# A change to a kernel

A Trainium2 kernel in raw Bass. Each change is traced through the code before it is run; then its result is given, and at the end why.

## The inputs

From the reference program:

~~~python
kernel_name = 'mk_xattn_ffn_d1_seqx_r8_8ed88a'
~~~

The reference program's inputs, by name, type and shape:

~~~text
x: float32 [8, 56, 128]
ctx_1024: float32 [8, 1500, 128]
L0_xattn_Wq: float32 [128, 1024]
L0_xattn_Wkv: float32 [128, 2048]
L0_xattn_Wo: float32 [1024, 128]
L0_xattn_g_in: float32 [128]
L0_xattn_g_out: float32 [128]
L0_xattn_null_kv: float32 [2, 64]
L0_ffn_w_gate: float32 [512, 128]
L0_ffn_w_up: float32 [512, 128]
L0_ffn_w_down: float32 [128, 512]
~~~

## The kernel

This version passes the check below. Parts that the changes do not touch are left out, as marked.

~~~python
from contextlib import ExitStack
import concourse.bass as bass
from concourse import mybir
ALU = mybir.AluOpType
ACT = mybir.ActivationFunctionType
AX = mybir.AxisListType
F32 = mybir.dt.float32
F32R = mybir.dt.float32r
BF16 = mybir.dt.bfloat16
P = 128
B, N, D = 8, 56, 128
M = 1500
H, DH = 16, 64
INNER = H * DH
FF = 512
PAIRS = H // 2
QT = P // H
TILES = N // QT
ROWS = TILES * P
CH, CR = 12, 125
BANK, BANKS = 500, 3
CB = CH // BANKS
NB = 2
GROUPS = B // NB
GR = NB * N
SLOTS = NB * TILES
AHEAD = 4
TA = 4
CA = TA * P
CBW = ROWS - CA
EPS = 1e-5
ROUND = 1.5 * 2.0 ** 23
SCALE = DH ** -0.5
START = [("copy", "wqT0", ("probsT", 0)), ("copy", "wqT1", ("probsT", 1)),
         ("copy", "wkT0", ("probsT", 2)), ("copy", "wkT1", ("probsT", 0)),
         ("copy", "wf0", ("probsT", 1)), ("copy", "wf1", ("probsT", 2)),
         ("copy", "wf2", ("probsT", 0)), ("copy", "wf3", ("probsT", 1)),
         ("split", "ct0", ("scores", 0)), ("split", "ct1", ("scores", 1)), ("split", "ct2", ("scores", 2)),
         ("read", "xT", ("attn", 0)), ("read", "wnk", ("side", 0)),
         ("split", "qk0", ("scores", 0)), ("read", "n0", ("attn", 0)),
         ("split", "qk1", ("scores", 1)), ("read", "n1", ("side", 0)),
         ("split", "qk2", ("scores", 2)), ("split", "qk3", ("scores", 0))]
VECTOR_ORDER = ("xT", "ct0", "ct1", "wnk", "ct2", "qk0", "n0", "qk1", "n1", "qk2", "qk3")
WARM = 12
N_START = len(START)
PREP = [(2, 0, "ct0"), (3, 0, "ct1"), (4, 0, "ct2"), (10, 0, "ct0"), (12, 0, "ct1"), (12, 1, "ct2")]
FOLD = [(8, 0, "qk0"), (8, 1, "qk1"), (9, 0, "qk2"), (9, 1, "qk3")]
FINISH = [(6, 1, "u0"), (7, 0, "u1"), (7, 1, "o"), (10, 1, "xt"), (11, 0, "gate"), (11, 1, "up"),
          (13, 0, "ht"), (13, 1, "down")]
WEIGHTS = [(4, 1, "wsum"), (5, 1, "wgT"), (6, 1, "wuT"), (7, 1, "wdT"), (10, 1, "nvoT"), (11, 0, "nvo")]
SPLIT = ("qk0", "qk1", "qk2", "qk3", "ct0", "ct1", "ct2")
EARLY = ("ct0", "ct1", "ct2", "qk0", "qk1", "qk2", "qk3", "xt")
HEADS = 4
POOL_OPS = 4
FINISH_OPS = 15
def steps_at(kind, u, place):
    steps = WEIGHTS if kind == "first" else FINISH
    if kind == "last":
        steps = steps + [x for x in PREP if x[0] < TILES]
    else:
        steps = steps + FOLD + PREP
    return [n for s, p, n in steps if (s, p) == (u, place)]
def steps_of(kind):
    return [n for u in range(SLOTS) for place in (0, 1) for n in steps_at(kind, u, place)]
N_FIRST, N_MIDDLE = len(steps_of("first")), len(steps_of("middle"))
N_SPLIT = len(PREP) + len(FOLD)
class Sides:
    def __init__(self, kind, g):
        self.n = self.split = 0
        self.base = 0 if kind == "first" else N_FIRST + N_MIDDLE * (g - 1)
        self.split_base = N_SPLIT * g
        if kind == "end":
            self.base = N_FIRST + N_MIDDLE * (GROUPS - 2) + len(steps_of("last"))
    def take(self, name):
        self.n += 1
        self.split += name in SPLIT
        return self.base + (self.n - 1), self.split_base + (self.split - 1)
def last_bank_at(v):
    return 2 * (v % AHEAD)
def wait(eng, semaphore, value):
    if isinstance(value, int) and value <= 0:
        return
    eng.wait_ge(semaphore, value)
def row(tensor, index):
    if isinstance(index, int):
        return tensor[0:GR, index, :]
    return tensor[0:GR, bass.ds(index, 1), :].rearrange("p a d -> p (a d)")
def build(nc, x, ctx, Wq, Wkv, Wo, g_in, g_out, null_kv, w_gate, w_up, w_down,
          identity, query_of, half_of, head_window, head_of, out):
    with ExitStack() as stack:
        def sb(name, shape, dt=F32):
            return stack.enter_context(nc.sbuf_tensor(name, shape, dt))
        def psum(name, shape, dt=F32):
            return stack.enter_context(nc.psum_tensor(name, shape, dt))
        def sem(name):
            return stack.enter_context(nc.semaphore(name))
        scores = psum("scores", [P, BANKS, 512])
        probsT = psum("probsT", [P, CH, P])
        attn = psum("attn", [P, 512])
        side = psum("side", [P, 512])
        side16 = side[:].bitcast(BF16)
        raw = sb("raw", [P, CH, D])
        ctx_hi = sb("ctx_hi", [P, 2, CH, D], F32R)
        ctx_lo = sb("ctx_lo", [P, 2, CH, D], F32R)
        ctxT_hi = sb("ctxT_hi", [P, 2, M], F32R)
        ctxT_lo = sb("ctxT_lo", [P, 2, M], F32R)
        qk_hi = sb("qk_hi", [P, 2, ROWS], F32R)
        qk_lo = sb("qk_lo", [P, 2, ROWS], F32R)
        qk_next = sb("qk_next", [P, ROWS])
        probs = sb("probs", [P, 2, M + 4])
        pT_hi = sb("pT_hi", [P, CH, ROWS], F32R)
        pT_lo = sb("pT_lo", [P, CH, ROWS], F32R)
        attnT = sb("attnT", [P, NB * ROWS])
        null_probs = sb("null_probs", [P, GROUPS * SLOTS])
        null_sel = sb("null_sel", [P, SLOTS, QT])
# ... lines 116 to 189 left out
        side_rounded = sem("side_rounded")
        side_tanh = sem("side_tanh")
        qk_stashed = sem("qk_stashed")
        qk_split = sem("qk_split")
        ctx_split = sem("ctx_split")
        scores_ready = sem("scores_ready")
        maxima_found = sem("maxima_found")
        neg_max_ready = sem("neg_max_ready")
        exp_done = sem("exp_done")
        sum_found = sem("sum_found")
        inv_ready = sem("inv_ready")
        probs_ready = sem("probs_ready")
        probsT_ready = sem("probsT_ready")
        pT_hi_ready = sem("pT_hi_ready")
        pT_lo_ready = sem("pT_lo_ready")
        attn_ready = sem("attn_ready")
        attn_drained = sem("attn_drained")
        finish_step = sem("finish_step")
        weights_step = sem("weights_step")
        weights_quantised = sem("weights_quantised")
        rounding_asked = sem("rounding_asked")
        pool_step = sem("pool_step")
        scales_ready = sem("scales_ready")
        null_sel_ready = sem("null_sel_ready")
        rows_quantised = sem("rows_quantised")
        out_written = sem("out_written")
        x_rows = x.rearrange("b n d -> (b n) d")
        out_rows = out.rearrange("b n d -> (b n) d")
        ctx_v = ctx.rearrange("b (p c) d -> b p c d", c=CH)
        attn_by_head = attnT[:].rearrange("p (t e i h) -> p t e i h", e=2, i=QT, h=PAIRS)
        def by_head(a, e):
            return a.rearrange("p (t e i h) -> p e h t i", e=2, i=QT, h=PAIRS)[:, e]
        def bank_of(name):
            kind, k = name
            return {"probsT": probsT[:, 4 * k:4 * k + 4, :].rearrange("p c n -> p (c n)"),
                    "scores": scores[:, min(k, BANKS - 1), :], "attn": attn[:], "side": side[:]}[kind] \
                if kind != "probsT" else probsT[:].rearrange("p (k c) n -> p k (c n)", k=BANKS)[:, k]
        block = stack.enter_context(nc.Block())
        @block.sync
        def _(sp):
# ... lines 230 to 232 left out
            sp.dma_start(wk, Wkv[:, 0:INNER]).then_inc(wk_loaded, 16)
            sp.dma_start(raw[0:CR, :, :], ctx_v[0]).then_inc(ctx_loaded, 16)
            sp.dma_start(gin[:], g_in.rearrange("(d a) -> d a", a=1)).then_inc(small_loaded, 16)
            for e in range(2):
# ... lines 237 to 241 left out
            def load(batch, transposed, count):
                sp.wait_ge(ctx_split, 2 * batch)
                sp.wait_ge(transposed, count)
                src = ctx_v[batch] if isinstance(batch, int) else \
                    ctx_v[bass.ds(batch, 1)].rearrange("a p c d -> p (a c) d")
                sp.dma_start(raw[0:CR, :, :], src).then_inc(ctx_loaded, 16)
            def store(group, kind):
                down = Sides(kind, group + 1).base + \
                    (steps_of(kind).index("down") if kind != "end" else len(FINISH) - 1)
                sp.wait_ge(side_drained, down + 1)
                dst = out_rows[GR * group:GR * group + GR, :] if isinstance(group, int) else \
                    out_rows[bass.ds(group * GR, GR), :]
                sp.dma_start(dst, result[0:GR, :]).then_inc(out_written, 16)
# ... lines 255 to 279 left out
        LATE = 16 * 9
        SMALL = 16 * 6
        @block.gpsimd
        def _(pool):
            def root(cols, count):
                pool.wait_ge(root_asked, count)
                pool.tensor_tensor(rstd[0:GR, 0:cols], ve[0:GR, 0:cols], minus_half[0:GR, 0:cols],
                                   ALU.pow).then_inc(root_done, 1)
            def split_low(batch, par):
                pool.wait_ge(ctx_split, 2 * batch + 1)
                pool.tensor_tensor(ctx_lo[0:CR, par, :, :], raw[0:CR, :, :], ctx_hi[0:CR, par, :, :].bitcast(F32),
                                   ALU.subtract).then_inc(ctx_split, 1)
            def split_low_qk(g):
                pool.wait_ge(qk_split, 2 * g + 1)
                pool.tensor_tensor(qk_lo[:, 1, :], qk_next[:], qk_hi[:, 1, :].bitcast(F32), ALU.subtract
                                   ).then_inc(qk_split, 1)
            def normalise(g, u):
                s, par = SLOTS * g + u, u % 2
                pool.wait_ge(inv_ready, s + 1)
                inv = inv_sum[:, par:par + 1]
                null_out = null_probs[:, s:s + 1] if isinstance(s, int) else null_probs[:, bass.ds(s, 1)]
                pool.tensor_tensor(null_out, probs[:, par, M:M + 1], inv, ALU.mult).then_inc(probs_ready, 1)
                pool.tensor_scalar(probs[:, par, 0:M], probs[:, par, 0:M], inv, 1.0, ALU.mult, ALU.mult
                                   ).then_inc(probs_ready, 1)
            def group(kind, g):
                for u in range(SLOTS):
                    j, v = divmod(u, TILES)
                    if kind != "first" and u in (8, 9):
                        root(1, 2 + 2 * (g - 1) + (u - 8) + 1)
                    if kind != "first" and u == 9:
                        round_rows(g - 1)
                    if kind != "first" and u == 12:
                        round_hidden(g - 1)
                    normalise(g, u)
                    if kind != "first" and u == 9:
                        scales(g - 1)
                    if u == 1:
                        split_low_qk(g)
                    if v == TILES - 1 and not (kind == "last" and j == NB - 1):
                        split_low(NB * g + j + 1, (j + 1) % 2)
            def carry():
                pool.tensor_tensor(f[0:GR, 14:15], minus_half[0:GR, 0:1], minus_half[0:GR, 0:1], ALU.mult)
            def round_rows(grp):
# ... lines 323 to 330 left out
                carry()
                pool.tensor_scalar(yq[0:GR, :], z[0:GR, :], ROUND, 1.0, ALU.subtract, ALU.mult
                                   ).then_inc(rows_quantised, 1)
            def scales(grp):
                pool.tensor_scalar(f[0:GR, 4:5], wmean[0:GR, 0:1], f[0:GR, 7:8], 0.5, ALU.mult, ALU.mult
                                   ).then_inc(pool_step, 1)
                pool.wait_ge(pool_step, POOL_OPS * grp + 3)
                carry()
                pool.tensor_scalar(f[0:GR, 5:6], wmean[0:GR, 1:2], f[0:GR, 7:8], f[0:GR, 4:5],
                                   ALU.mult, ALU.mult).then_inc(scales_ready, 1)
            def round_hidden(grp):
                pool.wait_ge(rounding_asked, 2 * grp + 2)
                carry()
                pool.tensor_scalar(hidden, hidden, f[0:GR, 3:4], ROUND, ALU.mult, ALU.add).then_inc(pool_step, 1)
                pool.wait_ge(pool_step, POOL_OPS * grp + 4)
                carry()
                pool.tensor_scalar(ff_q[0:GR, :], hidden, ROUND, 1.0, ALU.subtract, ALU.mult
                                   ).then_inc(rows_quantised, 1)
            pool.memset(minus_half[:], -0.5).then_inc(constants_set, 1)
# ... lines 350 to 353 left out
            split_low(0, 0)
            group("first", 0)
            with pool.Fori(1, GROUPS - 1) as g:
                group("middle", g)
            group("last", GROUPS - 1)
            root(1, 2 + 2 * (GROUPS - 1) + 1)
            root(1, 2 + 2 * (GROUPS - 1) + 2)
            round_rows(GROUPS - 1)
            scales(GROUPS - 1)
            round_hidden(GROUPS - 1)
        @block.scalar
        def _(act):
            def high_part(g, u):
                s = SLOTS * g + u - 2
                v, b = (u - 2) % TILES, NB * g + (u - 2) // TILES
                act.wait_ge(probsT_ready, s + 1)
                wait(act, attn_ready, 2 * (b - 1) + (1 if v < TA else 2))
                nc.scalar.copy(pT_hi[0:CR, :, v * P:(v + 1) * P], probsT[0:CR, :, :]).then_inc(pT_hi_ready, 1)
            def exps(g, u):
                s, par = SLOTS * g + u, u % 2
                act.wait_ge(neg_max_ready, s + 1)
                for k in range(BANKS):
                    n, at = (BANK + 1, last_bank_at(u % TILES)) if k == BANKS - 1 else (BANK, 0)
                    nc.scalar.activation(probs[:, par, k * BANK:k * BANK + n], scores[:, k, at:at + n], ACT.Exp,
                                         bias=neg_max[:, par:par + 1],
                                         accum_out=part_sum[:, par, k:k + 1]).then_inc(exp_done, 1)
            def round_qk(k, bank, rounded):
                e, h = k // 2, HEADS * (k % 2)
                src = bank[:, 0:HEADS * GR].rearrange("p (h j t i) -> p h j t i", h=HEADS, j=NB, i=QT)
                nc.scalar.copy(by_head(qk_next[:], e)[:, h:h + HEADS], src[:, :, 1]).then_inc(qk_stashed, 1)
                nc.scalar.copy(by_head(qk_hi[:, 0, :], e)[:, h:h + HEADS], src[:, :, 0]).then_inc(rounded, 1)
            def side_step(name, sides, g, par):
                n, r = sides.take(name)
                if name in ("o", "wsum", "nvoT", "nvo", "up", "down"):
                    return
                act.wait_ge(side_filled, n + 1)
                if name in ("ct0", "ct1", "ct2"):
                    k = int(name[2])
                    nc.scalar.copy(ctxT_hi[:, par, k * BANK:(k + 1) * BANK], side[:, 0:BANK]
                                   ).then_inc(side_rounded, 1)
                elif name[0:2] == "qk":
                    if name == "qk0":
                        act.wait_ge(qk_split, 2 * g + 2)
                    round_qk(int(name[2]), side, side_rounded)
                elif name in ("u0", "u1"):
                    k = int(name[1])
                    nc.scalar.copy(uT[:, 4 * k:4 * k + 4, :], side[:, 0:4 * GR].rearrange("p (h n) -> p h n", h=4)
                                   ).then_inc(side_drained, 1)
                elif name == "xt":
                    nc.scalar.copy(yqT[:, 0:GR], side16[:, 0:GR]).then_inc(side_drained, 1)
                elif name == "gate":
                    act.wait_ge(scales_ready, g)
                    nc.scalar.activation(hidden, side[0:GR, :], ACT.Tanh, scale=f[0:GR, 4:5]).then_inc(side_tanh, 1)
                elif name == "ht":
                    nc.scalar.copy(hqT[:, :, 0:GR], side16[:, 0:FF].rearrange("p (k n) -> p k n", n=P)[:, :, 0:GR]
                                   ).then_inc(side_drained, 1)
                elif name in ("wgT", "wuT", "wdT"):
                    dst = {"wgT": ff_gate, "wuT": ff_up, "wdT": ff_down}[name]
                    nc.scalar.copy(dst[:], side16[:, 0:FF]).then_inc(side_drained, 1)
            def drain_attn(g, u):
                j, v = divmod(u, TILES)
                b = NB * g + j - 1
                second = v == 5
                act.wait_ge(attn_ready, 2 * b + 1 + second)
                base = ROWS * ((j + 1) % 2)
                lo, hi = (CA, ROWS) if second else (0, CA)
                nc.scalar.copy(attnT[:, base + lo:base + hi], attn[:, 0:hi - lo]).then_inc(attn_drained, 1)
            def group(kind, g):
                sides = Sides(kind, g)
                for u in range(SLOTS):
                    j, v = divmod(u, TILES)
                    for name in steps_at(kind, u, 0):
                        side_step(name, sides, g, (j + 1) % 2)
                    if kind != "first" or u >= 2:
                        high_part(g, u)
                    for name in steps_at(kind, u, 1):
                        if name in EARLY:
                            side_step(name, sides, g, (j + 1) % 2)
                    exps(g, u)
                    for name in steps_at(kind, u, 1):
                        if name not in EARLY:
                            side_step(name, sides, g, (j + 1) % 2)
                    if v in (1, 5) and (kind != "first" or j == 1):
                        drain_attn(g, u)
            copied = [0]
            for n, (lane, name, bank) in enumerate(START):
                if lane == "read":
                    continue
                act.wait_ge(start_filled, n + 1)
                k = int(name[-1])
                if name[0:2] in ("wq", "wk"):
                    dst = wqT if name[1] == "q" else wkT
                    nc.scalar.copy(dst[:, 4 * k:4 * k + 4, :].rearrange("p h d -> p (h d)"), bank_of(bank)
                                   ).then_inc(start_copied, 1)
                elif name[0:2] == "wf":
                    if k == 0:
                        act.wait_ge(ctx_loaded, 16)
                        nc.scalar.copy(ctx_hi[0:CR, 0, :, :], raw[0:CR, :, :]).then_inc(ctx_split, 1)
                    nc.scalar.activation(fold[:, 4 * k:4 * k + 4, :].rearrange("p h d -> p (h d)"), bank_of(bank),
                                         ACT.Copy, scale=SCALE).then_inc(start_copied, 1)
                elif name[0:2] == "ct":
                    nc.scalar.copy(ctxT_hi[:, 0, k * BANK:(k + 1) * BANK], bank_of(bank)[:, 0:BANK]
                                   ).then_inc(start_rounded, 1)
                else:
                    round_qk(k, bank_of(bank), start_rounded)
            group("first", 0)
            with act.Fori(1, GROUPS - 1) as g:
                group("middle", g)
            group("last", GROUPS - 1)
            for u in (SLOTS, SLOTS + 1):
                high_part(GROUPS - 1, u)
            drain_attn(GROUPS - 1, SLOTS + 1)
            drain_attn(GROUPS - 1, SLOTS + 5)
            sides = Sides("end", GROUPS)
            for _, _, name in FINISH:
                side_step(name, sides, GROUPS, 0)
        @block.vector
        def _(dve):
            def max_banks(g, u):
                s, par = SLOTS * g + u, u % 2
                dve.wait_ge(scores_ready, 2 * s + 1)
                dve.tensor_reduce(part_max[:, par, 0:1], scores[:, 0:2, 0:BANK], AX.XY, ALU.max
                                  ).then_inc(maxima_found, 1)
            def max_last(g, u):
                s, par = SLOTS * g + u, u % 2
                dve.wait_ge(scores_ready, 2 * s + 2)
                at = last_bank_at(u % TILES)
                dve.tensor_reduce(part_max[:, par, 1:2], scores[:, 2, at:at + BANK + 1], AX.X, ALU.max
                                  ).then_inc(maxima_found, 1)
                dve.wait_ge(maxima_found, 2 * s + 2)
                dve.tensor_reduce(neg_max[:, par:par + 1], part_max[:, par, :], AX.X, ALU.max, negate=True
                                  ).then_inc(neg_max_ready, 1)
            def invert_sums(g, u):
                s, par = SLOTS * g + u, u % 2
                dve.wait_ge(exp_done, BANKS * (s + 1))
                dve.tensor_reduce(row_sum[:, par:par + 1], part_sum[:, par, :], AX.X, ALU.add).then_inc(sum_found, 1)
                dve.wait_ge(sum_found, s + 1)
                dve.reciprocal(inv_sum[:, par:par + 1], row_sum[:, par:par + 1]).then_inc(inv_ready, 1)
            def low_part(g, u):
                s, v = SLOTS * g + u - 2, (u - 2) % TILES
                dve.wait_ge(pT_hi_ready, s + 1)
                cols = slice(v * P, (v + 1) * P)
                dve.tensor_tensor(pT_lo[0:CR, :, cols], probsT[0:CR, :, :], pT_hi[0:CR, :, cols].bitcast(F32),
                                  ALU.subtract).then_inc(pT_lo_ready, 1)
            def split_high(batch, par):
                dve.wait_ge(ctx_loaded, 16 * (batch + 1))
                wait(dve, attn_ready, 2 * (batch - 1))
                dve.tensor_copy(ctx_hi[0:CR, par, :, :], raw[0:CR, :, :]).then_inc(ctx_split, 1)
            fin = [0, 0]
            def step(ins):
                fin[1] += 1
                ins.then_inc(finish_step, 1)
            def chain(ins):
                step(ins)
                dve.wait_ge(finish_step, FINISH_OPS * fin[0] + fin[1])
            def moments(src):
                chain(dve.bn_stats(stats[0:GR, 0, :], src))
                dve.memset(f[0:GR, 15:16], 0.0)
                chain(dve.bn_aggr(f[0:GR, 0:2], stats[0:GR, 0, :]))
                dve.tensor_scalar(ve[0:GR, 0:1], f[0:GR, 1:2], EPS, None, ALU.add).then_inc(root_asked, 1)
            def stable_norm(n):
                o = side[0:GR, 0:D]
                chain(dve.tensor_reduce(f[0:GR, 2:3], o, AX.X, ALU.max))
                chain(dve.reciprocal(f[0:GR, 3:4], f[0:GR, 2:3]))
                dve.tensor_scalar(z[0:GR, :], o, f[0:GR, 3:4], None, ALU.mult).then_inc(side_drained, 1)
            def norm_moments(n):
                dve.wait_ge(side_drained, n + 1)
                moments(z[0:GR, :])
            def residual(grp):
                chain(dve.scalar_tensor_tensor(z[0:GR, :], z[0:GR, :], f[0:GR, 0:1], gout[0:GR, :],
                                               ALU.subtract, ALU.mult))
                dve.wait_ge(root_done, 2 + 2 * grp + 1)
                chain(dve.scalar_tensor_tensor(x2[0:GR, :], z[0:GR, :], rstd[0:GR, 0:1], row(xin, grp),
                                               ALU.mult, ALU.add))
                moments(x2[0:GR, :])
            def centre():
                chain(dve.tensor_scalar(z[0:GR, :], x2[0:GR, :], f[0:GR, 0:1], None, ALU.subtract))
                chain(dve.tensor_reduce(f[0:GR, 2:3], z[0:GR, :], AX.X, ALU.max, apply_absolute_value=True))
            def quantise_rows(grp):
                dve.wait_ge(root_done, 2 + 2 * grp + 2)
                chain(dve.tensor_scalar(f[0:GR, 6:7], f[0:GR, 2:3], rstd[0:GR, 0:1], EPS, ALU.mult, ALU.max))
                chain(dve.tensor_scalar(f[0:GR, 7:8], f[0:GR, 6:7], 1.0 / 127.0, None, ALU.mult))
                dve.reciprocal(f[0:GR, 3:4], f[0:GR, 7:8]).then_inc(rounding_asked, 1)
            def hidden_size():
                chain(dve.tensor_reduce(f[0:GR, 2:3], hidden, AX.X, ALU.max, apply_absolute_value=True))
            def quantise_hidden():
                chain(dve.tensor_scalar(f[0:GR, 7:8], f[0:GR, 2:3], EPS, 1.0 / 127.0, ALU.max, ALU.mult))
                dve.reciprocal(f[0:GR, 3:4], f[0:GR, 7:8]).then_inc(rounding_asked, 1)
                step(dve.tensor_scalar(f[0:GR, 8:9], wmean[0:GR, 2:3], f[0:GR, 7:8], None, ALU.mult))
            def finish_between(u, grp, o_step):
                if u == 8:
                    norm_moments(o_step)
                elif u == 9:
                    centre()
                elif u == 12:
                    quantise_hidden()
            def finish_after(u, grp):
                if u == 8:
                    residual(grp)
                elif u == 9:
                    quantise_rows(grp)
                elif u == 11:
                    hidden_size()
            def low_ctxT(k, par, bank, drained):
                cols = slice(k * BANK, (k + 1) * BANK)
                dve.tensor_tensor(ctxT_lo[:, par, cols], bank[:, 0:BANK], ctxT_hi[:, par, cols].bitcast(F32),
                                  ALU.subtract).then_inc(drained, 1)
            def low_qk(k, bank, drained):
                e, h = k // 2, HEADS * (k % 2)
                src = bank[:, 0:HEADS * GR].rearrange("p (h j t i) -> p h j t i", h=HEADS, j=NB, i=QT)
                dve.tensor_tensor(by_head(qk_lo[:, 0, :], e)[:, h:h + HEADS], src[:, :, 0],
                                  by_head(qk_hi[:, 0, :], e)[:, h:h + HEADS].bitcast(F32), ALU.subtract
                                  ).then_inc(drained, 1)
            def split_high_qk(g):
                dve.wait_ge(qk_stashed, 4 * (g + 1))
                dve.tensor_copy(qk_hi[:, 1, :], qk_next[:]).then_inc(qk_split, 1)
            def side_step(name, sides, g, par):
                n, r = sides.take(name)
                grp = g - 1
                if name in SPLIT:
                    dve.wait_ge(side_rounded, r + 1)
                    if name[0] == "c":
                        low_ctxT(int(name[2]), par, side, side_drained)
                    else:
                        dve.wait_ge(qk_stashed, 4 * (g + 1) + int(name[2]) + 1)
                        low_qk(int(name[2]), side, side_drained)
                elif name == "wsum":
                    dve.wait_ge(side_filled, n + 1)
                    dve.tensor_scalar(wmean[:], side[:, 0:3], 1.0 / (FF * D), EPS, ALU.mult, ALU.max
                                      ).then_inc(side_drained, 1)
                    dve.wait_ge(side_drained, n + 1)
                    dve.reciprocal(wscale[:], wmean[:]).then_inc(weights_step, 1)
                    quantise_weights(0, None)
                elif name in ("wgT", "wuT"):
                    dve.wait_ge(side_filled, n + 1)
                    quantise_weights(1 if name == "wgT" else 2, n)
                elif name in ("nvoT", "nvo"):
                    dve.wait_ge(side_filled, n + 1)
                    dve.tensor_copy(nvo[:], side[:, 0:D]).then_inc(side_drained, 1)
                elif name == "u0":
                    dve.wait_ge(probs_ready, 2 * SLOTS * g)
                    cols = null_probs[:, SLOTS * grp:SLOTS * g] if isinstance(grp, int) else \
                        null_probs[:, bass.ds(grp * SLOTS, SLOTS)]
                    dve.tensor_tensor(null_sel[:], cols.unsqueeze(2).broadcast_to((P, SLOTS, QT)),
                                      sel[:].unsqueeze(1).broadcast_to((P, SLOTS, QT)), ALU.mult
                                      ).then_inc(null_sel_ready, 1)
                elif name == "o":
                    fin[0], fin[1] = grp, 0
                    dve.wait_ge(side_filled, n + 1)
                    stable_norm(n)
                elif name == "gate":
                    dve.wait_ge(side_tanh, grp + 1)
                    dve.scalar_tensor_tensor(hidden, hidden, 1.0, side[0:GR, :], ALU.add, ALU.mult
                                             ).then_inc(side_drained, 1)
                elif name == "up":
                    dve.wait_ge(side_filled, n + 1)
                    dve.scalar_tensor_tensor(hidden, hidden, f[0:GR, 5:6], side[0:GR, :], ALU.mult, ALU.mult
                                             ).then_inc(side_drained, 1)
                    dve.wait_ge(side_drained, n + 1)
                elif name == "down":
                    dve.wait_ge(side_filled, n + 1)
                    wait(dve, out_written, 16 * grp)
                    dve.wait_ge(finish_step, FINISH_OPS * grp + fin[1])
                    dve.scalar_tensor_tensor(result[0:GR, :], side[0:GR, 0:D], f[0:GR, 8:9], x2[0:GR, :],
                                             ALU.mult, ALU.add).then_inc(side_drained, 1)
            wst = [1]
            def weights_chain(ins):
                wst[0] += 1
                ins.then_inc(weights_step, 1)
            def sum_weights():
                dve.wait_ge(late_loaded, LATE)
                for k in range(3):
                    dve.tensor_reduce(wabs[:, k:k + 1], raw_ffn[:, k * FF:(k + 1) * FF], AX.X, ALU.add,
                                      apply_absolute_value=True).then_inc(weights_quantised, 1)
                dve.tensor_scalar(window, window, null_v[:, 0:1], None, ALU.mult).then_inc(weights_quantised, 1)
            def quantise_weights(k, n):
                w = raw_ffn[:, k * FF:(k + 1) * FF]
                dve.wait_ge(weights_step, 1)
                weights_chain(dve.tensor_scalar(w, w, wscale[:, k:k + 1], ROUND, ALU.mult, ALU.add))
                dve.wait_ge(weights_step, wst[0])
                weights_chain(dve.tensor_scalar(w, w, ROUND, 1.0, ALU.subtract, ALU.min))
                dve.wait_ge(weights_step, wst[0])
                dve.tensor_scalar(ff_q[:], w, -1.0, None, ALU.max).then_inc(weights_quantised, 1)
            def group(kind, g):
                sides = Sides(kind, g)
                o_step = sides.base + (steps_of(kind).index("o") if kind != "first" else 0)
                for u in range(SLOTS):
                    j, v = divmod(u, TILES)
                    max_banks(g, u)
                    for name in steps_at(kind, u, 0):
                        side_step(name, sides, g, (j + 1) % 2)
                    if kind != "first":
                        finish_between(u, g - 1, o_step)
                    max_last(g, u)
                    if "up" in steps_at(kind, u, 1):
                        side_step("up", sides, g, (j + 1) % 2)
                    if kind != "first" or u >= 2:
                        low_part(g, u)
                    for name in steps_at(kind, u, 1):
                        if name in SPLIT:
                            side_step(name, sides, g, (j + 1) % 2)
                    invert_sums(g, u)
                    if u == 1:
                        split_high_qk(g)
                    if v == TILES - 1 and not (kind == "last" and j == NB - 1):
                        split_high(NB * g + j + 1, (j + 1) % 2)
                    if kind == "first" and u == 3:
                        sum_weights()
                    for name in steps_at(kind, u, 1):
                        if name not in SPLIT and name != "up":
                            side_step(name, sides, g, (j + 1) % 2)
                    if kind != "first":
                        finish_after(u, g - 1)
            steps = [0]
            def start_chain(instructions):
                for ins in instructions:
                    steps[0] += 1
                    ins.then_inc(start_step, 1)
                dve.wait_ge(start_step, steps[0])
            def start_moments(src):
                start_chain([dve.bn_stats(stats[0:GR, k, :], src[0:GR, k, :]) for k in range(GROUPS)])
                start_chain([dve.bn_aggr(mv[0:GR, k, :], stats[0:GR, k, :]) for k in range(GROUPS)])
                dve.tensor_scalar(ve[0:GR, :], mv[0:GR, :, 1], EPS, None, ALU.add).then_inc(root_asked, 1)
# ... lines 677 to 679 left out
            start_chain([dve.tensor_scalar(xw[:, k, :], xin[0:GR, k, :], mv[0:GR, k, 0:1], rstd[0:GR, k:k + 1],
                                           ALU.subtract, ALU.mult) for k in range(GROUPS)])
            start_chain([dve.tensor_reduce(mxs[0:GR, :], xw, AX.X, ALU.max)])
            start_chain([dve.reciprocal(ve[0:GR, :], mxs[0:GR, :])])
# ... lines 684 to 691 left out
            for k in range(GROUPS):
                dve.tensor_scalar(xw[:, k, :], xw[:, k, :], mv[0:GR, k, 0:1], rstd[0:GR, k:k + 1],
                                  ALU.subtract, ALU.mult).then_inc(xn_ready, 1)
            names = [name for _, name, _ in START]
            for n in map(names.index, VECTOR_ORDER):
# ... lines 697 to 714 left out
                elif lane == "split":
                    k = int(name[-1])
                    dve.wait_ge(start_rounded, k + 1 if name[0] == "c" else 3 + k + 1)
                    if name[0] == "c":
                        low_ctxT(k, 0, src, start_split)
                    else:
                        dve.wait_ge(qk_stashed, k + 1)
                        low_qk(k, src, start_split)
            group("first", 0)
            with dve.Fori(1, GROUPS - 1) as g:
                group("middle", g)
# ... lines 726 to 741 left out
        def _(pe):
            def three_passes(out_ap, high, low, m_high, m_low, start, stop):
                nc.tensor.matmul(out_ap, high, m_high, start=start, stop=False)
                nc.tensor.matmul(out_ap, high, m_low, start=False, stop=False)
                return nc.tensor.matmul(out_ap, low, m_high, start=False, stop=stop)
            def score_banks(g, u, banks, prepared_at):
                j, v = divmod(u, TILES)
                s, par = SLOTS * g + u, j % 2
                if v == 0:
                    wait(pe, side_drained, prepared_at - (j == 0 and 0 in banks))
                    if j == 1 and 0 in banks:
                        pe.wait_ge(qk_split, 2 * g + 2)
                cols = slice(v * P, (v + 1) * P)
                for k in banks:
                    wait(pe, exp_done, BANKS * (s - 1) + k + 1)
                    keys = slice(k * BANK, (k + 1) * BANK)
                    at = last_bank_at(v) if k == BANKS - 1 else 0
                    if k == BANKS - 1 and at == 0:
                        n = min(AHEAD, TILES - v)
                        nc.tensor.matmul(scores[:, k, BANK:BANK + 2 * n - 1:2], ident[:],
                                         null_scores[:, s:s + n] if isinstance(s, int) else
                                         null_scores[:, bass.ds(s, n)], start=True, stop=True)
                    last = three_passes(scores[:, k, at:at + BANK], qk_hi[:, par, cols], qk_lo[:, par, cols],
                                        ctxT_hi[:, par, keys], ctxT_lo[:, par, keys], True, True)
                last.then_inc(scores_ready, 1)
            def transpose_probs(g, u):
                s, par = SLOTS * g + u - 2, u % 2
                pe.wait_ge(probs_ready, 2 * (s + 1))
                wait(pe, pT_lo_ready, s)
                for c in range(CH):
                    last = nc.tensor.transpose(probsT[0:CR, c, :], probs[:, par, c * CR:(c + 1) * CR], ident[:])
                last.then_inc(probsT_ready, 1)
            def probs_by_ctx(g, u):
                j, v = divmod(u, TILES)
                if v == TILES - 1:
                    b, jb, first, part, parts = NB * g + j, j, True, 0, 3
                elif v < 2:
                    b, jb, first, part, parts = NB * g + j - 1, j - 1, True, v + 1, 3
                else:
                    b, jb, first, part, parts = NB * g + j - 1, j - 1, False, v - 2, 4
                par = jb % 2
                lo, hi = (0, CA) if first else (CA, ROWS)
                if part == 0:
                    pe.wait_ge(pT_lo_ready, SLOTS * g + TILES * (j - (not first)) + (TA if first else TILES))
                    wait(pe, attn_drained, 2 * b + (not first))
                    pe.wait_ge(ctx_split, 2 * (b + 1))
                per = CH // parts
                for c in range(part * per, (part + 1) * per):
                    pairs = ((ctx_hi, pT_hi), (ctx_lo, pT_hi), (ctx_hi, pT_lo))
                    for i, (w, m) in enumerate(pairs):
                        last = nc.tensor.matmul(attn[:, 0:hi - lo], w[0:CR, par, c, :], m[0:CR, c, lo:hi],
                                                start=(c == 0 and i == 0), stop=(c == CH - 1 and i == 2))
                if part == parts - 1:
                    last.then_inc(attn_ready, 1)
            def transpose_ctx(k, bank):
                for i in range(CB):
                    last = nc.tensor.transpose(bank[:, i * CR:(i + 1) * CR], raw[0:CR, CB * k + i, :],
                                               ident[0:CR, 0:CR])
                return last
            def fold_queries(k, rows, bank):
                for i in range(HEADS):
                    last = nc.tensor.matmul(bank[:, i * GR:(i + 1) * GR], fold[:, HEADS * k + i, :], rows, start=True, stop=True)
                return last
            def side_step(name, sides, g, j):
                n, _ = sides.take(name)
                wait(pe, side_drained, n)
                if name in ("ct0", "ct1", "ct2"):
                    pe.wait_ge(ctx_loaded, 16 * (NB * g + j + 2))
                    last = transpose_ctx(int(name[2]), side)
                elif name[0:2] == "qk":
                    at = GR * (g + 1)
                    last = fold_queries(int(name[2]), xnT[:, at:at + GR] if isinstance(at, int) else
                                        xnT[:, bass.ds(at, GR)], side)
                elif name in ("u0", "u1"):
                    k = int(name[1])
                    if k == 0:
                        pe.wait_ge(attn_drained, 2 * NB * g)
                    for h in range(4 * k, 4 * k + 4):
                        for e in range(2):
                            last = nc.tensor.matmul(
                                side[e * DH:(e + 1) * DH, (h % 4) * GR:(h % 4 + 1) * GR],
                                wv[:, h * P + e * DH:h * P + (e + 1) * DH], attn_by_head[:, :, e, :, h],
                                start=True, stop=True)
                elif name == "o":
                    pe.wait_ge(null_sel_ready, g)
                    nc.tensor.matmul(side[0:GR, 0:D], null_sel[:].rearrange("p s i -> p (s i)"), nvo[:],
                                     start=True, stop=False)
                    for h in range(PAIRS):
                        last = nc.tensor.matmul(side[0:GR, 0:D], uT[:, h, :], wo[:, h, :],
                                                start=False, stop=(h == PAIRS - 1))
                elif name == "xt":
                    pe.wait_ge(rows_quantised, 2 * g - 1)
                    last = nc.tensor.transpose(side16[:, 0:GR], yq[0:GR, :], ident16[0:GR, 0:GR])
                elif name in ("gate", "up"):
                    w = ff_gate if name == "gate" else ff_up
                    last = nc.tensor.matmul(side[0:GR, :], yqT[:, 0:GR], w[:], start=True, stop=True)
                elif name == "ht":
                    pe.wait_ge(rows_quantised, 2 * g)
                    for k in range(FF // P):
                        last = nc.tensor.transpose(side16[:, k * P:k * P + GR], ff_q[0:GR, k * P:(k + 1) * P],
                                                   ident16[0:GR, 0:GR])
                elif name == "down":
                    for k in range(FF // P):
                        last = nc.tensor.matmul(side[0:GR, 0:D], hqT[:, k, 0:GR], ff_down[:, k * P:(k + 1) * P],
                                                start=(k == 0), stop=(k == FF // P - 1))
                elif name == "wsum":
                    pe.wait_ge(weights_quantised, 4)
                    last = nc.tensor.matmul(side[:, 0:3], ones[:], wabs[:], start=True, stop=True)
                elif name in ("wgT", "wuT", "wdT"):
                    pe.wait_ge(weights_quantised, 5 + ("wgT", "wuT", "wdT").index(name))
                    for k in range(FF // P):
                        last = nc.tensor.transpose(side16[:, k * P:(k + 1) * P], ff_q[:, k * P:(k + 1) * P],
                                                   ident16[:])
                elif name == "nvoT":
                    for h in range(PAIRS):
                        last = nc.tensor.matmul(side[:, 0:P], wo[:, h, :],
                                                window[:, :, PAIRS - 1 - h:2 * PAIRS - 1 - h],
                                                start=(h == 0), stop=(h == PAIRS - 1))
                elif name == "nvo":
                    last = nc.tensor.transpose(side[:, 0:D], nvo[:], ident[:])
                last.then_inc(side_filled, 1)
            def group(kind, g):
                sides = Sides(kind, g)
                prepared_at = sides.base
                for u in range(SLOTS):
                    j, v = divmod(u, TILES)
                    score_banks(g, u, (0, 1), prepared_at)
                    for name in steps_at(kind, u, 0):
                        side_step(name, sides, g, j)
                    if kind != "first" or u >= 2:
                        transpose_probs(g, u)
                    score_banks(g, u, (2,), prepared_at)
                    for name in steps_at(kind, u, 1):
                        side_step(name, sides, g, j)
                    if "ct2" in steps_at(kind, u, 0) + steps_at(kind, u, 1):
                        prepared_at = sides.base + sides.n
                    if kind != "first" or u >= TILES - 1:
                        probs_by_ctx(g, u)
            pe.wait_ge(constants_set, 2)
            for _ in range(WARM):
                nc.tensor.matmul(attn[:, 0:P], ones[:], ones[:], start=True, stop=True)
            lanes = {"copy": 0, "read": 0, "split": 0}
            for n, (lane, name, bank) in enumerate(START):
                done, banks = {"copy": (start_copied, 3), "read": (start_read, 2), "split": (start_split, 3)}[lane]
                wait(pe, done, lanes[lane] - banks + 1)
                lanes[lane] += 1
                out_bank = bank_of(bank)
                k = int(name[-1]) if name[-1].isdigit() else 0
                if name[0:3] in ("wqT", "wkT"):
                    w, loaded = (wq, wq_loaded) if name[1] == "q" else (wk, wk_loaded)
                    pe.wait_ge(loaded, 16)
                    if n == 0:
# ... lines 894 to 897 left out
                elif name[0:2] == "wf":
                    if k == 0:
                        pe.wait_ge(start_copied, 4)
                    for i in range(4):
                        e, hp = divmod(4 * k + i, PAIRS)
                        half = slice(e * DH, (e + 1) * DH)
                        last = nc.tensor.matmul(out_bank[:, i * P:(i + 1) * P], wqT[half, hp, :], wkT[half, hp, :],
                                                start=True, stop=True)
# ... lines 906 to 921 left out
                elif name == "n1":
                    pe.wait_ge(start_read, 3)
                    last = nc.tensor.matmul(out_bank[:, 0:GROUPS * GR], head_rows, n0, start=True, stop=True)
                else:
                    if k == 0:
                        pe.wait_ge(start_copied, 8)
                        pe.wait_ge(start_read, 1)
                    last = fold_queries(k, xnT[:, 0:GR], out_bank)
                last.then_inc(start_filled, 1)
            pe.wait_ge(start_split, 7)
            pe.wait_ge(start_read, 5)
            group("first", 0)
            with pe.Fori(1, GROUPS - 1) as g:
                group("middle", g)
            group("last", GROUPS - 1)
            for u in range(SLOTS, SLOTS + TILES - 1):
                if u < SLOTS + 2:
                    transpose_probs(GROUPS - 1, u)
                probs_by_ctx(GROUPS - 1, u)
            sides = Sides("end", GROUPS)
            for _, _, name in FINISH:
                side_step(name, sides, GROUPS, 0)
_INS = ["x", "ctx_1024", "L0_xattn_Wq", "L0_xattn_Wkv", "L0_xattn_Wo", "L0_xattn_g_in", "L0_xattn_g_out",
        "L0_xattn_null_kv", "L0_ffn_w_gate", "L0_ffn_w_up", "L0_ffn_w_down"]
def kernel(**inputs):
    import numpy as _np
    import concourse.bacc as _bacc
    from concourse import mybir as _mybir
    from concourse.bass_utils import run_bass_kernel_spmd as _run
    nc = _bacc.Bacc("TRN2", target_bir_lowering=False, num_devices=1)
    arrays = {n: _np.ascontiguousarray(inputs[n]) for n in _INS}
# ... lines 953 to 961 left out
    args = [nc.dram_tensor(f"in_{n}_dram", a.shape, _mybir.dt.from_np(a.dtype), kind="ExternalInput").ap()
            for n, a in arrays.items()]
    out = nc.dram_tensor("out_0_dram", (B, N, D), _mybir.dt.float32, kind="ExternalOutput").ap()
    build(nc, *args, out)
    got = _run(nc, [{f"in_{n}_dram": a for n, a in arrays.items()}], core_ids=[0])
    return got.results[0]["out_0_dram"]
~~~

## The check

Each version is built for the chip and then run in the instruction-level simulator with its race detector on. The run must end, and the outputs must be finite and agree with the reference within bounds. A version can fail by a data race, a semaphore race, a deadlock, NaN or inf, wrong values, a read of memory that it has not written, or a refusal by the build. The simulator fills memory that was never written with NaN and refuses most reads of bytes that still belong to an earlier tile.

## Change 1, to the kernel above

~~~diff
--- before.py
+++ after.py
@@ -25,9 +25,8 @@
 GR = NB * N
 SLOTS = NB * TILES
 AHEAD = 4
-TA = 4
-CA = TA * P
-CBW = ROWS - CA
+TA, TA_LAST = 3, 4
+LATE_C = 8
 EPS = 1e-5
 ROUND = 1.5 * 2.0 ** 23
 SCALE = DH ** -0.5
@@ -75,6 +74,9 @@
         self.n += 1
         self.split += name in SPLIT
         return self.base + (self.n - 1), self.split_base + (self.split - 1)
+def part_columns(kind, j, second):
+    at = P * (TA_LAST if kind == "last" and j == NB - 1 else TA)
+    return (at, ROWS) if second else (0, at)
 def last_bank_at(v):
     return 2 * (v % AHEAD)
 def wait(eng, semaphore, value):
@@ -199,6 +201,8 @@
         sum_found = sem("sum_found")
         inv_ready = sem("inv_ready")
         probs_ready = sem("probs_ready")
+        late_hi_ready = sem("late_hi_ready")
+        late_lo_ready = sem("late_lo_ready")
         probsT_ready = sem("probsT_ready")
         pT_hi_ready = sem("pT_hi_ready")
         pT_lo_ready = sem("pT_lo_ready")
@@ -367,8 +371,14 @@
                 s = SLOTS * g + u - 2
                 v, b = (u - 2) % TILES, NB * g + (u - 2) // TILES
                 act.wait_ge(probsT_ready, s + 1)
-                wait(act, attn_ready, 2 * (b - 1) + (1 if v < TA else 2))
-                nc.scalar.copy(pT_hi[0:CR, :, v * P:(v + 1) * P], probsT[0:CR, :, :]).then_inc(pT_hi_ready, 1)
+                wait(act, attn_ready, 2 * (b - 1) + (1 if v <= TA else 2))
+                c = LATE_C if v == TA else CH
+                nc.scalar.copy(pT_hi[0:CR, 0:c, v * P:(v + 1) * P], probsT[0:CR, 0:c, :]).then_inc(pT_hi_ready, 1)
+            def late_high(g, u):
+                b = NB * g + (u - 2) // TILES
+                wait(act, attn_ready, 2 * (b - 1) + 2)
+                nc.scalar.copy(pT_hi[0:CR, LATE_C:CH, TA * P:(TA + 1) * P], probsT[0:CR, LATE_C:CH, :]
+                               ).then_inc(late_hi_ready, 1)
             def exps(g, u):
                 s, par = SLOTS * g + u, u % 2
                 act.wait_ge(neg_max_ready, s + 1)
@@ -410,13 +420,13 @@
                 elif name in ("wgT", "wuT", "wdT"):
                     dst = {"wgT": ff_gate, "wuT": ff_up, "wdT": ff_down}[name]
                     nc.scalar.copy(dst[:], side16[:, 0:FF]).then_inc(side_drained, 1)
-            def drain_attn(g, u):
+            def drain_attn(kind, g, u):
                 j, v = divmod(u, TILES)
                 b = NB * g + j - 1
                 second = v == 5
                 act.wait_ge(attn_ready, 2 * b + 1 + second)
                 base = ROWS * ((j + 1) % 2)
-                lo, hi = (CA, ROWS) if second else (0, CA)
+                lo, hi = part_columns(kind if u >= SLOTS else "", (j + 1) % 2, second)
                 nc.scalar.copy(attnT[:, base + lo:base + hi], attn[:, 0:hi - lo]).then_inc(attn_drained, 1)
             def group(kind, g):
                 sides = Sides(kind, g)
@@ -433,8 +443,10 @@
                     for name in steps_at(kind, u, 1):
                         if name not in EARLY:
                             side_step(name, sides, g, (j + 1) % 2)
+                    if v == TA + 2:
+                        late_high(g, u)
                     if v in (1, 5) and (kind != "first" or j == 1):
-                        drain_attn(g, u)
+                        drain_attn(kind, g, u)
             copied = [0]
             for n, (lane, name, bank) in enumerate(START):
                 if lane == "read":
@@ -462,8 +474,8 @@
             group("last", GROUPS - 1)
             for u in (SLOTS, SLOTS + 1):
                 high_part(GROUPS - 1, u)
-            drain_attn(GROUPS - 1, SLOTS + 1)
-            drain_attn(GROUPS - 1, SLOTS + 5)
+            drain_attn("last", GROUPS - 1, SLOTS + 1)
+            drain_attn("last", GROUPS - 1, SLOTS + 5)
             sides = Sides("end", GROUPS)
             for _, _, name in FINISH:
                 side_step(name, sides, GROUPS, 0)
@@ -492,9 +504,15 @@
             def low_part(g, u):
                 s, v = SLOTS * g + u - 2, (u - 2) % TILES
                 dve.wait_ge(pT_hi_ready, s + 1)
+                c = LATE_C if v == TA else CH
                 cols = slice(v * P, (v + 1) * P)
-                dve.tensor_tensor(pT_lo[0:CR, :, cols], probsT[0:CR, :, :], pT_hi[0:CR, :, cols].bitcast(F32),
+                dve.tensor_tensor(pT_lo[0:CR, 0:c, cols], probsT[0:CR, 0:c, :], pT_hi[0:CR, 0:c, cols].bitcast(F32),
                                   ALU.subtract).then_inc(pT_lo_ready, 1)
+            def late_low(g, u):
+                dve.wait_ge(late_hi_ready, NB * g + (u - 2) // TILES + 1)
+                cols = slice(TA * P, (TA + 1) * P)
+                dve.tensor_tensor(pT_lo[0:CR, LATE_C:CH, cols], probsT[0:CR, LATE_C:CH, :],
+                                  pT_hi[0:CR, LATE_C:CH, cols].bitcast(F32), ALU.subtract).then_inc(late_lo_ready, 1)
             def split_high(batch, par):
                 dve.wait_ge(ctx_loaded, 16 * (batch + 1))
                 wait(dve, attn_ready, 2 * (batch - 1))
@@ -653,6 +671,8 @@
                         if name in SPLIT:
                             side_step(name, sides, g, (j + 1) % 2)
                     invert_sums(g, u)
+                    if v == TA + 2:
+                        late_low(g, u)
                     if u == 1:
                         split_high_qk(g)
                     if v == TILES - 1 and not (kind == "last" and j == NB - 1):
@@ -766,12 +786,15 @@
                 last.then_inc(scores_ready, 1)
             def transpose_probs(g, u):
                 s, par = SLOTS * g + u - 2, u % 2
+                j, v = divmod(u, TILES)
                 pe.wait_ge(probs_ready, 2 * (s + 1))
                 wait(pe, pT_lo_ready, s)
                 for c in range(CH):
+                    if c == LATE_C and v == TA + 3:
+                        pe.wait_ge(late_lo_ready, NB * g + j + 1)
                     last = nc.tensor.transpose(probsT[0:CR, c, :], probs[:, par, c * CR:(c + 1) * CR], ident[:])
                 last.then_inc(probsT_ready, 1)
-            def probs_by_ctx(g, u):
+            def probs_by_ctx(kind, g, u):
                 j, v = divmod(u, TILES)
                 if v == TILES - 1:
                     b, jb, first, part, parts = NB * g + j, j, True, 0, 3
@@ -780,9 +803,10 @@
                 else:
                     b, jb, first, part, parts = NB * g + j - 1, j - 1, False, v - 2, 4
                 par = jb % 2
-                lo, hi = (0, CA) if first else (CA, ROWS)
+                lo, hi = part_columns(kind if u >= SLOTS - 1 else "", jb % 2, not first)
+                tiles = hi // P
                 if part == 0:
-                    pe.wait_ge(pT_lo_ready, SLOTS * g + TILES * (j - (not first)) + (TA if first else TILES))
+                    pe.wait_ge(pT_lo_ready, SLOTS * g + TILES * (j - (not first)) + tiles)
                     wait(pe, attn_drained, 2 * b + (not first))
                     pe.wait_ge(ctx_split, 2 * (b + 1))
                 per = CH // parts
@@ -876,7 +900,7 @@
                     if "ct2" in steps_at(kind, u, 0) + steps_at(kind, u, 1):
                         prepared_at = sides.base + sides.n
                     if kind != "first" or u >= TILES - 1:
-                        probs_by_ctx(g, u)
+                        probs_by_ctx(kind, g, u)
             pe.wait_ge(constants_set, 2)
             for _ in range(WARM):
                 nc.tensor.matmul(attn[:, 0:P], ones[:], ones[:], start=True, stop=True)
@@ -937,7 +961,7 @@
             for u in range(SLOTS, SLOTS + TILES - 1):
                 if u < SLOTS + 2:
                     transpose_probs(GROUPS - 1, u)
-                probs_by_ctx(GROUPS - 1, u)
+                probs_by_ctx("last", GROUPS - 1, u)
             sides = Sides("end", GROUPS)
             for _, _, name in FINISH:
                 side_step(name, sides, GROUPS, 0)
~~~

### Trace

**Step 1. The hunks.**
- Constants: `TA=4`, `CA`, `CBW` become `TA, TA_LAST = 3, 4` and `LATE_C = 8`.
- `part_columns`: (0,384)/(384,896) normally, (0,512)/(512,896) for the last batch.
- Semaphores `late_hi_ready`, `late_lo_ready` are added.
- ACT `high_part`: `v <= TA` picks the weaker wait, and tile 3 copies only chunks 0–7. `late_high` copies chunks 8–11.
- ACT `drain_attn` takes `kind` and the new bounds. `late_high` is called at v==5, before the drain. The tail calls pass "last".
- DVE `low_part` is cut to 8 chunks for tile 3. `late_low` is called at v==5 after `invert_sums`.
- PE `transpose_probs` waits on `late_lo_ready` before chunk 8 at v==6.
- PE `probs_by_ctx` takes `kind`, the new bounds and `tiles = hi // P`.

**Step 2. Sizes.** QT=8, TILES=7, ROWS=896, SLOTS=14, GROUPS=4, so there are 8 batches. The widest part is 512 fp32 columns, 2048 bytes, exactly the `attn` bank, as the Trainium skill's PSUM page allows for one matmul. `start` is still set only at c=0, i=0 of each part, so the bank's bits are cleared at either width. `attn` has one open part at a time.

**Step 3. Do producer and drain agree on the split?** In `probs_by_ctx`, u ≤ 12 passes "" and gives 384. In group "last", u=13 has j=1, v=6, jb=1, so it gives 512. Tail u=14,15 have j=2, jb=1: first part, 512. u=16..19 give (512,896). The drains at u=15 and 19 compute (2+1)%2=1 with "last": 512 and 384 columns. In-loop drains at u<14 use "", and in the last group they drain batches 5 and 6, which PE computed at 384. In "middle", u=13 passes "middle", hence 384. The two sides match, and `attnT` columns 0..895 are filled for each batch.

**Step 4. Does tile 3 of batch b overwrite data that batch b-1's second part still reads?** That part now reads columns 384..895, tile 3 included, chunks 0–2, 3–5, 6–8, 9–11 at v=2,3,4,5. `high_part` for tile 3 runs at v=5 under `attn_ready >= 2(b-1)+1`, which covers the first part only. It also waits `probsT_ready >= s+1`, raised by the last transpose at v=5, issued after the v=4 matmuls (chunks 6–8). The tensor engine page states that matmuls start and complete in program order, and a PE transpose is a matmul. Chunks 0–8 are therefore finished when ACT writes 0–7. The concurrent v=5 matmuls read 9–11. Closed. `low_part` inherits the order through `pT_hi_ready`.

**Step 5. Chunks 8–11 of tile 3.** `late_high` waits `2*(b-1)+2`, the end of batch b-1's second part. Batch 0: value 0, skipped, nothing earlier. Batch 1 (u=12, 10//7=1): 2. Batch 7: 14. `late_low` follows `late_hi_ready >= b+1`, one increment per batch, so its `pT_lo` write has the same guard.

**Step 6. Tiles 0–2 and 4–6.** Tiles 0–2 write columns 0..383; batch b-1's first part read only those, ended by `2(b-1)+1`. Batch 7's wider first part has no successor. Tiles 4–6 wait for the second part. Closed.

**Step 7. `probsT` reuse.** PE at v=6 writes tile 4. Chunks 0–7 wait `pT_lo_ready >= s`, with s=4 at u=6: tile 3's `low_part` is the fourth increment. Chunks 8–11 wait `late_lo_ready >= NB*g+j+1`: 1 at u=6, 2 at u=13, 8 for batch 7. The `late_low` at u=5, 12 supplies exactly those, and it follows `late_high`. No earlier transpose falls between, since v=5's is tile 3 itself.

**Step 8. Bank collisions?** Each chunk is 512 bytes, so chunks 0–3, 4–7 and 8–11 occupy three separate banks. ACT's `late_high` reads the third bank while DVE's `low_part` may read the first two and PE may write the first two for tile 4. The cut at 8 falls on a bank boundary. `late_low` starts after `late_high`; ACT's next `probsT` read waits for the v=6 transposes, which wait for `late_low`. No engine pair shares a bank.

**Step 9. Are tile 3's late chunks present before use?** Batch 7's first part reads tile 3 from u=13 on, and its own wait asks only `pT_lo_ready` of 42+7+4=53, which omits late chunks. PE, however, executed `transpose_probs` at u=13 earlier in its queue, with the wait for 8 on `late_lo_ready`. That covers both `pT_hi` and `pT_lo`. Second parts of other batches start at the following v=2, after the same wait. For ordinary first parts, 3 tiles are needed and columns end at 384. Closed.

**Step 10. Deadlock, slot 5 in "first".** ACT: exps, then the `wgT` copy, then `late_high` with no wait on `attn_ready`. PE's `wgT` needs `weights_quantised` 5, raised by DVE at u=4 in `wsum`, before `late_low` at u=5. `wuT` at u=6 needs 6, raised after `late_low` at u=5. No cycle.

**Step 11. Deadlock, slot 12 and middle slots.** `late_high` waits for `attn_ready` from PE's v=5 `probs_by_ctx`. PE reaches it after the score banks and, at u=12, `ct2`; that needs `ct1` drained by DVE, which comes before its `late_low`. ACT handles `ct2` early, before `exps`. The v=5 `drain_attn` directly behind already waits for the same count. DVE `late_low` needs only ACT after `exps(u)`, whose `neg_max` DVE produced earlier. PE at v=6 then waits for DVE, whose chain ends in PE work of v=5. No cycle.

**Step 12. Counts and tail.** `late_*` have one producer, one waiter, 8 increments each. Tail transposes are at v=0,1, so no late wait. `attn_drained` still advances twice per batch. The tail's DVE lines are left out, but tile 3 of batch 7 is handled at u=12. Whether a left-out line names `CA` or `CBW` is not visible; every printed use was replaced.

**Step 13. Operands.** The new ACT copy and DVE subtract are 3-D patterns on partitions 0..124, PSUM read, SBUF write, with one PSUM input on DVE. `attnT` reuse is unchanged: `u0`/`u1` precede the matmuls whose `attn_ready` permits the next overwrite.

**Step 14. Weighing.** No fault was found. The riskiest access is the early write of tile 3's chunks 0–7 while the previous second part is open; `act.wait_ge(probsT_ready, s + 1)` closes it, with PE's in-order completion. The forecast is a pass.

Verdict before the run: it passes the check (chance of passing: 92 in 100).

### Result

The version passed the check.

## Why change 1 passed

A near version failed with a data race:

~~~text
PsumBankConflict: PSUM bank conflict (core 0): Activation READ(probsT) and the earlier DVE READ(probsT) both use PSUM bank 5, partitions 0-31, and nothing orders them: the earlier instruction is DVE instruction #91 and engine Activation is only synchronized with DVE instructions through #90.
Prior Instruction I-1207 : DVE TensorTensor wait:S[pT_hi_ready]>=4 out=[dt.float32r@pT_lo_set+384:[[10752, 125], [896, 9], [1, 128]]] in=[dt.float32@probsT_set:[[1536, 125], [1, 1152]], dt.float32@pT_hi_set+384:[[10752, 125], [896, 9], [1, 128]]] op=AluOpType.subtract  update:S[pT_lo_ready]++1
[cut]
~~~

From that version to this one:

~~~diff
--- before.py
+++ after.py
@@ -27,5 +27,5 @@
 AHEAD = 4
 TA, TA_LAST = 3, 4
-LATE_C = 9
+LATE_C = 8
 EPS = 1e-5
 ROUND = 1.5 * 2.0 ** 23
~~~

The easiest place to break is bank sharing between ACT and DVE in slot 5. `late_high` on ACT waits only for `attn_ready` (value 0 for batch 0, so skipped). Nothing orders it against DVE's `low_part` of tile 3, released by the same `pT_hi_ready` increment that precedes `late_high` on ACT.

`probsT` holds twelve chunks of 128 fp32, 512 bytes each, four per 2048-byte bank. With `LATE_C = 8`, `low_part` reads 8 × 512 = 4096 bytes, exactly two banks. `late_high` reads chunks 8 to 11, the third bank alone.

With `LATE_C = 9` the DVE read has 1152 elements, 4608 bytes, so chunk 8 puts 512 bytes in the third bank. The message shows this read with `pT_hi_ready>=4`, tile 3 of batch 0, against an Activation read of `probsT` in bank 5. The Activation side is cut; it is likely `late_high`. The bytes are disjoint, but the bank is shared.

The deciding rule is in the message and in the Trainium skill's PSUM page: two engines may not touch one bank and quadrant unordered, read against read included. `late_low` and the next transposes into chunks 8 to 11 are ordered by `late_hi_ready` and `late_lo_ready`.

The trace in hindsight. The forecast was right. Step 8 decided it: four 512-byte chunks per bank, so "The cut at 8 falls on a bank boundary". Recounted and agreeing: 53 for batch 7's first part, late waits 1, 2 and 8, `attn_ready` 14 for batch 7, eight increments per late semaphore. Step 4 correctly places chunks 6–8 before the v=5 transposes. The pass settles step 12's open doubt about left-out uses of `CA` or `CBW` as far as build and simulator go; a chip was not run.

To carry over. When a copy and a subtract of one PSUM tensor are split so that two engines work on different pieces unordered, check in bytes that the cut falls on a 2 KiB bank boundary; disjoint chunks, and even two reads, are not enough.
